# A change to a kernel

A Trainium2 kernel in raw Bass. Each change is traced through the code before it is run; then its result is given, and at the end why.

## The kernel

This version passes the check below. Parts that the changes do not touch are left out, as marked.

~~~python
from contextlib import ExitStack
import concourse.bass as bass
from concourse import mybir
F32 = mybir.dt.float32
I32 = mybir.dt.int32
F16 = mybir.dt.float16
BF16 = mybir.dt.bfloat16
ALU = mybir.AluOpType
ACT = mybir.ActivationFunctionType
AX = mybir.AxisListType.X
B, T, D = 2, 1024, 128
P = 128
NT = B * T // P
TB = T // P
CH = 512
NC = B * T // CH
H1, DK = 16, 8
E0, NG, TKG, K0, NSH = 16, 4, 2, 4, 2
WR = 4
SEG = 256
SEGS = T // SEG
H3, KPH = 16, 4
LAT = H3 * KPH
E1, TOPK = 8, 2
HG = 4
NHG = H3 // HG
# ... lines 27 to 32 stand in the diff
    def __call__(self, ins):
        self.n += 1
        ins.then_inc(self.sem, 1)
        self.eng.wait_ge(self.sem, self.base + self.n)
        return ins
def rsqrt(nc, link, y, x, t):
    link(nc.vector.tensor_scalar(y.bitcast(I32), x.bitcast(I32), 1, None, ALU.logical_shift_right))
    link(nc.vector.tensor_scalar(y.bitcast(I32), y.bitcast(I32), -1.0, RSQRT_SEED, ALU.mult, ALU.add))
    for _ in range(3):
        link(nc.vector.tensor_tensor(t, y, y, ALU.mult))
        link(nc.vector.scalar_tensor_tensor(out=t, in0=x, scalar=-0.5, in1=t, op0=ALU.mult, op1=ALU.mult))
        link(nc.vector.scalar_tensor_tensor(out=y, in0=t, scalar=1.5, in1=y, op0=ALU.add, op1=ALU.mult))
def ln_moments(nc, link, stats, small):
    mean, rstd, dif, cv = (small[:, k, :] for k in range(4))
    nc.vector.tensor_tensor(dif, stats[:, :, 1], stats[:, :, 4], ALU.subtract)
    nc.vector.tensor_tensor(mean, stats[:, :, 1], stats[:, :, 4], ALU.add)
    link(nc.vector.tensor_tensor(cv, stats[:, :, 2], stats[:, :, 5], ALU.add))
    nc.vector.tensor_scalar(mean, mean, 0.5, None, ALU.mult)
    nc.vector.tensor_scalar(cv, cv, 1.0 / D, LN_EPS, ALU.mult, ALU.add)
    link(nc.vector.tensor_tensor(dif, dif, dif, ALU.mult))
    link(nc.vector.scalar_tensor_tensor(out=cv, in0=dif, scalar=0.25, in1=cv, op0=ALU.mult, op1=ALU.add))
    rsqrt(nc, link, rstd, cv, dif)
def layer_norm(nc, link, dst, src, stats, small, done, n=NT):
    for i in range(n):
        ins = nc.vector.bn_stats(stats[:, i, :], src[:, i, :])
    link(ins)
    ln_moments(nc, link, stats, small)
    for i in range(n):
        nc.vector.tensor_scalar(dst[:, i, :], src[:, i, :], small[:, 0, i:i + 1], small[:, 1, i:i + 1],
                                ALU.subtract, ALU.mult).then_inc(done, 1)
def seg_tiles(c):
    n = SEG // P
    return [b * TB + c * n + q for b in range(B) for q in range(n)]
def build(nc, a, out, stage):
    ctx = ExitStack()
    with ctx:
        def sb(name, shape, dt=F32):
            return ctx.enter_context(nc.sbuf_tensor(name, shape, dt))
        def sem(name):
            return ctx.enter_context(nc.semaphore(name))
        banks = ctx.enter_context(nc.psum_tensor("banks", [P, 8, 512], F32))
        ps = [banks[:, i, :] for i in range(8)]
        m = {
            "x": sb("x", [P, NT, D]), "xn": sb("xn", [P, NT, D]), "xT": sb("xT", [P, B * T]),
            "stats": sb("stats", [P, NT, 6]), "small": sb("small", [P, 4, NT]),
            "ident": sb("ident", [P, P]), "banks": banks,
        }
        g = {"ld_x": [sem(f"ld_x{i}") for i in range(NC)], "ld_id": sem("ld_id")}
        with ExitStack() as own:
            gated_recurrence(nc, own, a, m, g, ps)
        with ExitStack() as both:
            m["wt"] = both.enter_context(nc.sbuf_tensor("wt", [P, WR, 3, D], F32))
            m["comb"] = both.enter_context(nc.sbuf_tensor("comb", [P, NT, E0], F32))
            if stage >= 2:
                with ExitStack() as own:
                    grouped_experts(nc, own, a, m, g, ps)
            if stage >= 3:
                with ExitStack() as own:
                    gelu_recurrence(nc, own, a, m, g, ps)
        if stage >= 4:
            with ExitStack() as own:
                attention_experts(nc, own, a, m, g, ps)
        stored = sem("stored")
        with nc.Block() as block:
            @block.sync
            def _(sp):
                o = out.rearrange("b (i p) d -> p (b i) d", p=P)
                for c in range(NC):
                    sp.dma_start(o[:, 4 * c:4 * c + 4, :], m["x"][:, 4 * c:4 * c + 4, :]).then_inc(stored, 16)
                sp.wait_ge(stored, 16 * NC)
def scoped(nc, own):
    def sb(name, shape, dt=F32):
        return own.enter_context(nc.sbuf_tensor(name, shape, dt))
    def sem(name):
        return own.enter_context(nc.semaphore(name))
    return sb, sem
def gated_recurrence(nc, own, a, m, g, ps):
    sb, sem = scoped(nc, own)
    x, xn, xT, stats, small, ident = (m[k] for k in ("x", "xn", "xT", "stats", "small", "ident"))
    wT = sb("wT", [P, 3, D])
    wk_rep = sb("wk_rep", [P, DK, P])
    wo_rep = sb("wo_rep", [P, DK, D])
    par = sb("par", [P, 4, H1])
    qT = sb("qT", [P, B * T])
# ... lines 117 to 125 left out
    S = sb("S", [P, 2, T])
    qS = sb("qS", [P, 2, T])
    ld_w, ld_p, ld_o = sem("a_ld_w"), sem("a_ld_p"), sem("a_ld_o")
# ... lines 129 to 137 left out
    with nc.Block() as block:
        @block.sync
        def _(sp):
            xin = a["x"].rearrange("b (i p) d -> p (b i) d", p=P)
            for c in range(NC):
                sp.dma_start(x[:, 4 * c:4 * c + 4, :], xin[:, 4 * c:4 * c + 4, :]).then_inc(g["ld_x"][c], 16)
            for k, name in enumerate(("W_gamma", "b_gamma", "W_lambda", "b_lambda")):
                src = a[name].rearrange("(o h) -> o h", o=1)
                sp.dma_start(par[:, k, :], src.broadcast_to([P, H1])).then_inc(ld_p, 16)
        @block.scalar
        def _(act):
            act.dma_start(ident[:], a["ident"]).then_inc(g["ld_id"], 16)
            for k, name in enumerate(("WkT", "WqT", "WvT")):
                act.dma_start(wT[:, (1, 0, 2)[k], :], a[name]).then_inc(ld_w, 16)
# ... lines 152 to 154 left out
            for c in range(NC):
                act.wait_ge(xT_ps, 4 * c + 4)
                nc.scalar.copy(xT[:, CH * c:CH * c + CH], ps[c][:]).then_inc(xT_done, 1)
# ... lines 158 to 161 left out
            for c in range(NC):
                for k, dst in enumerate((qT, vT)):
                    act.wait_ge(proj, 2 * c + k + 1)
                    nc.scalar.copy(dst[:, CH * c:CH * c + CH], ps[4 + (2 * c + k) % 4][:]).then_inc(proj_out, 1)
# ... lines 166 to 169 left out
            nc.scalar.copy(rho_x[:].rearrange("p i (h v) -> p (i h) v", v=DK), spread(gat[:, 2])).then_inc(rho_spread, 1)
            for c in range(NC):
                act.wait_ge(exp_ps, 2 * c + 1)
                nc.scalar.copy(rhoE[:, CH * c:CH * c + CH], ps[2 * (c % 2)][:]).then_inc(rho_out, 1)
        @block.gpsimd
        def _(pool):
            pool.wait_ge(ld_w, 48)
            for j in range(DK):
                src = wT[:, 1, j::DK].rearrange("p (h o) -> p h o", o=1).broadcast_to([P, H1, DK])
                nc.gpsimd.tensor_copy(wk_rep[:, j, :].rearrange("p (h v) -> p h v", v=DK), src).then_inc(rep, 1)
# ... lines 180 to 190 left out
        def _(pe):
            pe.wait_ge(g["ld_id"], 16)
            for i in range(NT):
                pe.wait_ge(xn_done, i + 1)
                nc.tensor.transpose(ps[i // 4][:, P * (i % 4):P * (i % 4) + P], xn[:, i, :], ident[:]).then_inc(xT_ps, 1)
            pe.wait_ge(ld_w, 48)
# ... lines 197 to 208 left out
            for c in range(NC):
# ... lines 210 to 215 left out
                for k in range(2):
                    for i in range(4):
                        mm = nc.tensor.transpose(ps[2 * (c % 2) + k][:, P * i:P * i + P],
                                                 (rho_x, g_x)[k][:, 4 * c + i, :], ident[:])
                    mm.then_inc(exp_ps, 1)
# ... lines 221 to 225 left out
            def key_column(n):
                if n >= 2:
                    pe.wait_ge(w_done, n - 1)
                for h in range(2):
                    c = T * (n // DK) + CH * h
                    mm = nc.tensor.matmul(ps[2 * (n % 2) + h][:], wk_rep[:, n % DK, :], xT[:, c:c + CH],
                                          start=True, stop=True)
                mm.then_inc(k_ps, 1)
            key_column(0)
            for n in range(B * DK):
# ... lines 236 to 239 left out
                for i in range(TB):
                    mm = nc.tensor.matmul(ps[4 + 2 * b + i // 4][:, P * (i % 4):P * (i % 4) + P],
                                          qS[:, n % 2, P * i:P * i + P], wo_rep[:, j, :],
                                          start=(j == 0 and i % 4 == 0), stop=(j == DK - 1), skip_group_check=True)
                mm.then_inc(o_ps, 1)
        @block.vector
        def _(ve):
# ... lines 247 to 250 left out
            for c in range(NC):
# ... lines 252 to 254 left out
                nc.vector.tensor_reduce(s2[:, 4 * c:4 * c + 4, :],
                                        ksq[:, 4 * c:4 * c + 4, :].rearrange("p i (h j) -> p i h j", j=DK),
                                        AX, ALU.add).then_inc(s_done, 1)
# ... lines 258 to 266 left out
            for k in range(2):
                link(nc.vector.tensor_tensor(gat[:, k], s1[:], bc(2 * k), ALU.mult))
                ins = nc.vector.tensor_tensor(gat[:, k], gat[:, k], bc(2 * k + 1), ALU.add)
                if k == 0:
                    link(ins)
            ins.then_inc(z_done, 1)
# ... lines 273 to 286 left out
            for n in range(B * DK):
                b = n // DK
                ve.wait_ge(k_ps, n + 1)
                for h in range(2):
                    ins = nc.vector.tensor_tensor(w[:, n % 2, CH * h:CH * h + CH],
                                                  uT[:, T * b + CH * h:T * b + CH * h + CH],
                                                  ps[2 * (n % 2) + h][:], ALU.mult)
                ins.then_inc(w_done, 1)
# ... lines 295 to 297 left out
                nc.vector.tensor_tensor_scan(S[:, n % 2, :], rhoE[:, T * b:T * b + T], w[:, n % 2, :], 0.0,
                                             ALU.mult, ALU.add).then_inc(S_done, 1)
            for b in range(B):
                ve.wait_ge(o_ps, DK * (b + 1))
                for h in range(2):
                    i = TB * b + 4 * h
                    xs = x[:, i:i + 4, :].rearrange("p i d -> p (i d)")
                    nc.vector.tensor_tensor(xs, xs, ps[4 + 2 * b + h][:], ALU.add)
def turn_tiles(nc, eng, ps, src, ident, ready, turned, first=0):
    for i in range(first, first + NT):
        eng.wait_ge(ready, i + 1)
        nc.tensor.transpose(ps[i // 4][:, P * (i % 4):P * (i % 4) + P], src[:, i, :], ident[:]).then_inc(turned, 1)
def grouped_experts(nc, own, a, m, g, ps):
    sb, sem = scoped(nc, own)
    x, xn, xT, stats, small, ident = (m[k] for k in ("x", "xn", "xT", "stats", "small", "ident"))
    wt, comb = m["wt"], m["comb"]
    wsh = sb("b_wsh", [P, NSH, 3, D])
    rw = sb("b_rw", [P, E0])
# ... lines 316 to 323 left out
    tot = sb("b_tot", [P, NT])
    th = sb("b_th", [P, 2, CH])
    act_ = sb("b_act", [P, 2, CH])
    ld_c, ld_s, ld_w = sem("b_ld_c"), sem("b_ld_s"), [sem(f"b_ld_w{j}") for j in range(WR)]
    dve, xn_done, xT_ps, xT_done = sem("b_dve"), sem("b_xn"), sem("b_xT_ps"), sem("b_xT")
    logit, esig = sem("b_logit"), sem("b_esig")
    h_ps, u_ps, th_done, hu_done, y_ps, acc_done = (sem("b_" + n) for n in ("h", "u", "th", "hu", "y", "acc"))
    gtmp = sem("b_gtmp")
    SHARED = NSH * NC
    first = xT[:].rearrange("p (b t) -> p b t", b=B)[:, :, 0:SEG]
    with nc.Block() as block:
        @block.sync
        def _(sp):
            sp.dma_start(rw[:], a["router0"]).then_inc(ld_c, 16)
            sp.dma_start(bias[:], a["bias0"].rearrange("(o e) -> o e", o=1).broadcast_to([P, E0])).then_inc(ld_c, 16)
            sp.dma_start(low_e[:].rearrange("p i j -> p (i j)"),
                         a["low_e"].rearrange("(o e) -> o e", o=1).broadcast_to([P, E0 * E0])).then_inc(ld_c, 16)
            sp.dma_start(low_g[:].rearrange("p i j -> p (i j)"),
                         a["low_g"].rearrange("(o e) -> o e", o=1).broadcast_to([P, NG * NG])).then_inc(ld_c, 16)
            for k in range(NSH):
                sp.dma_start(wsh[:, k].rearrange("p m c -> p (m c)"), a["moe0"][E0 + k]).then_inc(ld_s, 16)
            w = a["moe0"][0:E0].rearrange("(f k) r c -> k f r c", k=WR)
            for j in range(WR):
                sp.dma_start(wt[:, j].rearrange("p m c -> p (m c)"), w[j, 0]).then_inc(ld_w[j], 16)
            with nc.sync.Fori(1, E0 // WR) as f:
                for j in range(WR):
                    sp.wait_ge(y_ps, f * WR + (SHARED - WR + j + 1))
                    sp.dma_start(wt[:, j].rearrange("p m c -> p (m c)"),
                                 w[j, bass.ds(f, 1)].rearrange("o r c -> r (o c)")).then_inc(ld_w[j], 16)
        @block.scalar
        def _(act):
            for c in range(NC):
                act.wait_ge(xT_ps, 4 * c + 4)
                nc.scalar.copy(xT[:, CH * c:CH * c + CH], ps[c][:]).then_inc(xT_done, 1)
# ... lines 358 to 361 left out
            def half_tanh(n, k):
                act.wait_ge(h_ps, n + 1)
# ... lines 364 to 369 left out
        def _(pe):
            turn_tiles(nc, pe, ps, xn, ident, xn_done, xT_ps)
            pe.wait_ge(ld_c, 64)
            pe.wait_ge(xT_done, NC)
            for i in range(NT):
                mm = nc.tensor.matmul(ps[4][:, E0 * i:E0 * i + E0], xT[:, P * i:P * i + P], rw[:], start=True, stop=True)
            mm.then_inc(logit, 1)
            pe.wait_ge(esig, 1)
            def up(n, k, w, cols):
                pe.wait_ge(hu_done, n + 1)
                nc.tensor.matmul(ps[k][:], w[:, 0, :], cols, start=True, stop=True).then_inc(h_ps, 1)
                nc.tensor.matmul(ps[2 + k][:], w[:, 1, :], cols, start=True, stop=True).then_inc(u_ps, 1)
            def down(n, k, w):
                pe.wait_ge(hu_done, n + 3)
                pe.wait_ge(acc_done, n + 1)
                for i in range(4):
                    mm = nc.tensor.matmul(ps[4 + k][:, P * i:P * i + P], act_[:, k, P * i:P * i + P],
                                          w[:, 2, :], start=True, stop=True)
                mm.then_inc(y_ps, 1)
# ... lines 389 to 394 left out
            pe.wait_ge(ld_w[0], 16)
            up(SHARED, 0, wt[:, 0], first)
            down(SHARED - 1, 1, wsh[:, NSH - 1])
            with nc.tensor.Fori(0, E0 // WR - 1) as f:
                for j in range(WR):
                    nxt = (j + 1) % WR
                    pe.wait_ge(ld_w[nxt], f * 16 + (16 if j + 1 < WR else 32))
                    up(f * WR + (SHARED + j + 1), (j + 1) % 2, wt[:, nxt], first)
                    down(f * WR + (SHARED + j), j % 2, wt[:, j])
            for j in range(WR):
                n = SHARED + E0 - WR + j
                if j + 1 < WR:
                    pe.wait_ge(ld_w[j + 1], 16 * (E0 // WR))
# ... lines 408 to 410 left out
        def _(ve):
            link = Chain(ve, dve)
            nc.vector.memset(tot[:], 0.0).then_inc(hu_done, 2)
            nc.vector.memset(rk[:], 0.0).then_inc(acc_done, 2)
# ... lines 415 to 446 left out
            def silu(n, k):
                ve.wait_ge(th_done, n + 1)
                nc.vector.scalar_tensor_tensor(out=act_[:, k, :], in0=th[:, k, :], scalar=1.0, in1=ps[k][:],
                                               op0=ALU.add, op1=ALU.mult).then_inc(gtmp, 1)
# ... lines 451 to 453 left out
            def accumulate(n, k, tiles, weight):
                ve.wait_ge(y_ps, n + 1)
                ve.wait_ge(acc_done, n + 2)
                for q, i in enumerate(tiles):
                    ins = nc.vector.scalar_tensor_tensor(out=x[:, i, :], in0=ps[4 + k][:, P * q:P * q + P],
                                                         scalar=weight(i), in1=x[:, i, :], op0=ALU.mult, op1=ALU.add)
                ins.then_inc(acc_done, 1)
            def shared(n):
                accumulate(n, n % 2, range(4 * (n % NC), 4 * (n % NC) + 4), lambda i: 0.5)
            def expert(n, k, e):
                accumulate(n, k, seg_tiles(0), lambda i: comb[:, i, bass.ds(e, 1)])
# ... lines 465 to 477 left out
def ranks(nc, link, out, val, scratch, low, n):
# ... lines 479 to 481 left out
    own = val.rearrange("p t (i o) -> p t i o", o=1).broadcast_to([P, NT, n, n])
# ... lines 483 to 488 left out
def gelu_recurrence(nc, own, a, m, g, ps):
    sb, sem = scoped(nc, own)
    x, xn, xT, stats, small, ident = (m[k] for k in ("x", "xn", "xT", "stats", "small", "ident"))
    wt, comb = m["wt"], m["comb"]
# ... lines 493 to 496 left out
    GATE, TANH, UP, GATED, HIDDEN, DOWN, ADD = 0, 2, 4, 3, 7, 10, 12
# ... lines 498 to 513 left out
    ld_a, ld_w = sem("c_lda"), [sem(f"c_ld_w{j}") for j in range(WR)]
# ... lines 515 to 519 left out
    y_ps, nrm = sem("c_y"), sem("c_nrm")
# ... lines 521 to 527 left out
    with nc.Block() as block:
        @block.sync
        def _(sp):
            for k, name in enumerate(("AT", "BT", "CT")):
                sp.dma_start(wABC[:, k, :], a[name]).then_inc(ld_a, 16)
            for k, name in enumerate(("gamma", "beta")):
                sp.dma_start(gb[:, k, :], a[name].rearrange("(o e) -> o e", o=1).broadcast_to([P, D])).then_inc(ld_a, 16)
            w = a["moe0"][0:E0].rearrange("(f k) r c -> k f r c", k=WR)
            with nc.sync.Fori(0, SEGS - 1) as c:
                with nc.sync.Fori(0, E0 // WR) as f:
                    for j in range(WR):
                        sp.wait_ge(down_ps, c * (4 * E0) + f * (4 * WR) + 4 * (j + 1))
                        sp.dma_start(wt[:, j].rearrange("p m c -> p (m c)"),
                                     w[j, bass.ds(f, 1)].rearrange("o r c -> r (o c)")).then_inc(ld_w[j], 16)
        @block.scalar
        def _(act):
            nc.scalar.preload_act_table(ACT.Gelu)
            def chunk(c, beside):
                act.wait_ge(nxT_ps, c + 1)
                nc.scalar.copy(nxT[:].rearrange("p b t -> p (b t)"), ps[0][:]).then_inc(nxT_done, 1)
# ... lines 548 to 584 left out
        def _(pe):
# ... lines 586 to 591 left out
            def beside_step(s, c, r, tiles):
                j, w = s // SLOT, s % SLOT
                before = tiles + 4 * j
                if GATE <= w < GATE + 4 or UP <= w < UP + 4:
                    up = w >= UP
                    i = w % 4
                    if w == GATE:
                        pe.wait_ge(ld_w[j], c * (16 * (E0 // WR)) + r * 16 + 16)
# ... lines 600 to 602 left out
                    nc.tensor.matmul(ps[2 * up + i // 2][:, P * (i % 2):P * (i % 2) + P], wt[:, j, int(up), :],
                                     xT[:, bass.ds(t, P)], start=True, stop=True).then_inc(up_ps if up else gate_ps, 1)
# ... lines 605 to 609 left out
            def chunk(c, beside):
                for i in range(4):
                    pe.wait_ge(nx_done, c * 4 + (i + 1))
                    mm = nc.tensor.transpose(ps[0][:, P * i:P * i + P], nx[:, i, :], ident[:])
                mm.then_inc(nxT_ps, 1)
# ... lines 615 to 634 left out
            pe.wait_ge(kept, T // HALF + 2)
            for i in range(NT):
                hp = hall[:].rearrange("p b t -> p (b t)")[:, P * i:P * i + P]
                nc.tensor.matmul(ps[i // 4][:, P * (i % 4):P * (i % 4) + P], hp, wABC[:, 2, :],
                                 start=True, stop=True).then_inc(y_ps, 1)
        @block.vector
        def _(ve):
# ... lines 642 to 647 left out
            def norm(n, link, tiles):
                for i in range(4):
                    ins = nc.vector.bn_stats(stats4[:, i, :], tiles[i])
                link(ins)
# ... lines 652 to 664 left out
            def beside_step(s, c, r, tiles):
                j, w = s // SLOT, s % SLOT
                before = tiles + 4 * j
                if GATED <= w < GATED + 4:
                    i = w - GATED
                    ve.wait_ge(th_done, before + (2 * (i // 2) + 2))
                    nc.vector.scalar_tensor_tensor(out=hid[:, i, :], in0=th[:, i, :], scalar=1.0,
                                                   in1=ps[i // 2][:, P * (i % 2):P * (i % 2) + P],
                                                   op0=ALU.add, op1=ALU.mult).then_inc(gated, 1)
                elif HIDDEN <= w < HIDDEN + 4:
# ... lines 675 to 679 left out
                elif ADD <= w < ADD + 4:
# ... lines 681 to 684 left out
                    nc.vector.scalar_tensor_tensor(out=xc[:, i, :], in0=ps[i // 2][:, P * (i % 2):P * (i % 2) + P],
                                                   scalar=cc[:, i, bass.ds(r * WR + j, 1)], in1=xc[:, i, :],
                                                   op0=ALU.mult, op1=ALU.add).then_inc(added, 1)
            def chunk(c, beside):
                with nc.vector.Fori(0, ROUNDS) as r:
                    steps = c * SEG + r * RING
                    tiles = c * (4 * E0) + r * (4 * WR)
                    for s in range(RING):
                        ve.wait_ge(hf_done, steps + (s + 1))
                        nc.vector.tensor_tensor(h2[:, s, :], hf[:, s, :], h1[:, s, :], ALU.subtract).then_inc(h2_done, 1)
                        if beside:
                            beside_step(s, c, r, tiles)
                if beside:
# ... lines 698 to 701 left out
            ve.wait_ge(xc_in, 3 * (SEGS - 1))
            for i in range(NT):
                ve.wait_ge(y_ps, i + 1 if i % 4 else i + 4)
                ins = nc.vector.bn_stats(stats[:, i, :], ps[i // 4][:, P * (i % 4):P * (i % 4) + P])
            link(ins)
            ln_moments(nc, link, stats, small)
            for i in range(NT):
                ins = nc.vector.tensor_scalar(xn[:, i, :], ps[i // 4][:, P * (i % 4):P * (i % 4) + P],
                                              small[:, 0, i:i + 1], small[:, 1, i:i + 1], ALU.subtract, ALU.mult)
            link(ins)
            whole = lambda k: gb[:, k, :].rearrange("p (o e) -> p o e", o=1).broadcast_to([P, NT, D])
            link(nc.vector.tensor_tensor(xn[:], xn[:], whole(0), ALU.mult))
            link(nc.vector.tensor_tensor(xn[:], xn[:], whole(1), ALU.add))
# ... lines 715 to 724 stand in the diff
GROUPS = B * NHG
UNITS = HG * TB
AHEAD = 8
PIECES = 4
PIECE = T // PIECES
NM = 1 + 2 * PARTS
TURN_AT = 6
MAX_AT = UNITS - 2
READ = 2 * PIECES
def selections():
    import numpy as np
    sel = np.zeros((2, H3, KPH, NHG, 2, PARTS, HG, 32), np.float32)
    for h in range(H3):
        for t, parts in enumerate(TERMS):
            for side in range(2):
# ... lines 740 to 749 stand in the diff
    col = sb("d_col", [P, 3 + HG])
    vb = sb("d_vb", [P, LAT])
    sel = sb("d_sel", [P, NHG, 2, PARTS, P], BF16)
    idb = sb("d_idb", [P, P], BF16)
    qk = sb("d_qk", [P, B * T])
    part = sb("d_part", [P, PARTS, B * T], BF16)
    vall = sb("d_vall", [P, GROUPS, TB, HG, KPH])
    vs = sb("d_vs", [P, 2, TB, HG, 32])
    rows = sb("d_rows", [P, 2, GROUPS, T], BF16)
    km = sb("d_km", [P, 2, HG, T], BF16)
    qh = sb("d_qh", [P, 2, HG, T], BF16)
    qm = sb("d_qm", [P, 2, T], BF16)
    mx = sb("d_mx", [P, 2, TB, HG])
# ... lines 763 to 765 left out
    ex = sb("d_ex", [P, NE, T])
    ot = sb("d_ot", [P, T])
    rs = sb("d_rs", [P, TB, HG])
    ao = sb("d_ao", [P, NT, LAT])
    aoT = xT[0:LAT]
    ld_c, dve, xn_done, xT_ps, xT_done = (sem("d_" + n) for n in ("ldc", "dve", "xn", "xT_ps", "xT"))
    qk_ps, qk_done, split, v_ps, v_done, hs_in = (sem("d_" + n) for n in ("qk_ps", "qk", "split", "v_ps", "v", "hs"))
    r_ps, r_out, km_done, qh_done, vs_done = (sem("d_" + n) for n in ("r_ps", "r_out", "km", "qh", "vs"))
    s_ps, s_max, qm_ps, qm_out = (sem("d_" + n) for n in ("s_ps", "smax", "qm_ps", "qm_out"))
    e_ps, e_done, pv, ot_done, ot_ps, ao_done = (sem("d_" + n) for n in ("e_ps", "e", "pv", "ot", "ot_ps", "ao"))
    aoT_ps, aoT_done, mla_ps, fin = (sem("d_" + n) for n in ("aoT_ps", "aoT", "mla_ps", "fin"))
    ready, mdve, rs_done = sem("d_ready"), sem("d_mdve"), sem("d_rs")
    aov = ao[:].rearrange("p (b s) (g c) -> p b g s c", b=B, g=NHG)
# ... lines 779 to 785 stand in the diff
        with engine.Fori(1, GROUPS // 2 - 1) as f:
            for k in range(2):
                body(f * 2 + k, k, True, 2)
        body(GROUPS - 2, 0, True, 1)
        body(GROUPS - 1, 1, True, 0)
    with nc.Block() as block:
        @block.sync
        def _(sp):
            sp.dma_start(wqk[:], a["wqk"]).then_inc(ld_c, 16)
            sp.dma_start(wv[:], a["wv1"]).then_inc(ld_c, 16)
            sp.dma_start(wo[:], a["wo1"]).then_inc(ld_c, 16)
            sp.dma_start(col[:, 0:1], a["bqk"].rearrange("(p o) -> p o", o=1)).then_inc(ld_c, 16)
            sp.dma_start(col[:, 1:2], a["ob1"].rearrange("(p o) -> p o", o=1)).then_inc(ld_c, 16)
            sp.dma_start(col[:, 2:3 + HG], a["rows"]).then_inc(ld_c, 16)
# ... lines 800 to 805 stand in the diff
            for c in range(NC):
                act.wait_ge(xT_ps, 4 * c + 4)
                nc.scalar.copy(xT[:, CH * c:CH * c + CH], ps[c][:]).then_inc(xT_done, 1)
            act.wait_ge(ld_c, LOADS)
            for c in range(NC):
                act.wait_ge(qk_ps, c + 1)
                nc.scalar.activation(qk[:, CH * c:CH * c + CH], ps[4 + c][:], ACT.Identity, bias=col[:, 0:1]).then_inc(qk_done, 1)
            nc.scalar.preload_act_table(ACT.Exp)
            for i, (n, side, h) in enumerate(SPREADS):
                act.wait_ge(r_ps, i + 1)
                dst = rows[:, side, n, CH * h:CH * h + CH]
                if side:
                    nc.scalar.activation(dst, bank_of(i)[:], ACT.Identity, bias=col[:, 2:3]).then_inc(r_out, 1)
                else:
                    nc.scalar.copy(dst, bank_of(i)[:]).then_inc(r_out, 1)
            def q_rows(n, k, h):
                act.wait_ge(qm_ps, n * 2 + (h + 1))
                nc.scalar.copy(qm[:, k, CH * h:CH * h + CH], ps[h][:]).then_inc(qm_out, 1)
            def take_outputs(n, h):
                act.wait_ge(pv, n * (TB * PIECES) + (READ + (TB - 1) * PIECES + 2 * (h + 1)))
                nc.scalar.copy(ot[:, CH * h:CH * h + CH], ps[6 + h][:]).then_inc(ot_done, 1)
            def group(n, k, before, after):
                for u in range(UNITS):
                    if after and u >= MAX_AT:
# ... lines 830 to 833 left out
                    nc.scalar.activation(ex[:, u % NE, :], banks[:, 2 + 2 * (u % 2):4 + 2 * (u % 2), :].rearrange("p k c -> p (k c)"),
                                         ACT.Exp, scale=0.5).then_inc(e_done, 1)
                    if before and u in (2, 3):
                        if before is not FIRST:
# ... lines 838 to 844 left out
            for c in range(NC):
                act.wait_ge(aoT_ps, 4 * c + 4)
                nc.scalar.copy(aoT[:, CH * c:CH * c + CH], ps[c][0:LAT, :]).then_inc(aoT_done, 1)
            for c in range(NC):
                act.wait_ge(mla_ps, c + 1)
                nc.scalar.activation(mla[:, CH * c:CH * c + CH], ps[4 + c][:], ACT.Identity, bias=col[:, 1:2]).then_inc(fin, 1)
        @block.gpsimd
        def _(pool):
# ... lines 853 to 855 left out
            nc.gpsimd.tensor_tensor(x[:], x[:], xn[:], ALU.add).then_inc(hs_in, 1)
            def one_head_rows(dst, side, n, done):
                for hh in range(HG):
                    src = rows[:, side, bass.ds(n, 1), :].rearrange("p o t -> p (o t)")
                    nc.gpsimd.tensor_tensor(dst[:, hh, :], src, col[:, 3 + hh:4 + hh].broadcast_to([P, T]), ALU.mult).then_inc(done, 1)
            def values_of(n, k):
                src = vall[:, bass.ds(n, 1)].rearrange("p o s h k -> p (o s) h k")
                nc.gpsimd.tensor_copy(vs[:, k, :, :, 0:KPH], src).then_inc(vs_done, 1)
            pool.wait_ge(ld_c, LOADS)
# ... lines 865 to 868 left out
            pool.wait_ge(v_done, B)
# ... lines 870 to 880 left out
            with nc.gpsimd.Fori(0, GROUPS // 2 - 1) as f:
# ... lines 882 to 885 left out
        def _(pe):
            turn_tiles(nc, pe, ps, xn, ident, xn_done, xT_ps)
            pe.wait_ge(ld_c, LOADS)
            for c in range(NC):
                pe.wait_ge(xT_done, c + 1)
                nc.tensor.matmul(ps[4 + c][:], wqk[:], xT[:, CH * c:CH * c + CH], start=True, stop=True).then_inc(qk_ps, 1)
# ... lines 892 to 895 left out
            def spread(i):
# ... lines 897 to 900 left out
                for k in range(PARTS):
                    if i < 4:
                        pe.wait_ge(split, PARTS * (c // CH) + k + 1)
                    mm = nc.tensor.matmul(bank_of(i)[:], sel[:, n % NHG, side, k, :], part[:, k, c:c + CH],
                                          start=(k == 0), stop=(k == PARTS - 1))
                mm.then_inc(r_ps, 1)
# ... lines 907 to 922 left out
            def q_and_max(n, h, seen):
# ... lines 924 to 927 left out
                for i in range(4):
                    mm = nc.tensor.matmul(ps[h][:, P * i:P * i + P], mrow[:, 4 * h + i].rearrange("p h c -> p (h c)"), idb[:],
                                          start=False, stop=True, skip_group_check=True)
                mm.then_inc(qm_ps, 1)
            def weights(n, k, u, before):
# ... lines 933 to 935 left out
                for h in range(2):
                    mm = nc.tensor.matmul(ps[2 + 2 * (u % 2) + h][:], km[:, k, hh, P * tt:P * tt + P],
                                          qm[:, k, CH * h:CH * h + CH], start=True, stop=True)
                mm.then_inc(e_ps, 1)
            def values(n, k, v):
# ... lines 941 to 944 left out
                for hh in range(HG):
                    mm = nc.tensor.matmul(ps[6 + c // CH][32 * hh:32 * hh + 32, c % CH:c % CH + PIECE], vs[:, k, tt, hh, :],
# ... lines 947 to 949 left out
                mm.then_inc(pv, 1)
# ... lines 951 to 960 left out
            def turn_outputs(n, h, seen):
                pe.wait_ge(ot_done, n * 2 + (h + 1))
                pe.wait_ge(s_max, seen)
                for i in range(TB // 2):
                    mm = nc.tensor.transpose(ps[h][:, P * i:P * i + P], ot[:, CH * h + P * i:CH * h + P * i + P], ident[:])
                mm.then_inc(ot_ps, 1)
            def group(n, k, before, after):
                for u in range(UNITS):
# ... lines 969 to 978 left out
                    at = u - (TURN_AT if turns else MAX_AT)
# ... lines 980 to 993 left out
                    if turns:
                        pe.wait_ge(ao_done, n * 2 + (at - 1))
                    else:
                        pe.wait_ge(qm_out, n * 2 + (3 + at))
# ... lines 998 to 1001 left out
            pe.wait_ge(v_done, B)
# ... lines 1003 to 1023 left out
            for i in range(NT):
                nc.tensor.transpose(ps[i // 4][0:LAT, P * (i % 4):P * (i % 4) + P], ao[:, i, :], ident[:]).then_inc(aoT_ps, 1)
            for c in range(NC):
                pe.wait_ge(aoT_done, c + 1)
                nc.tensor.matmul(ps[4 + c][:], wo[:], aoT[:, CH * c:CH * c + CH], start=True, stop=True).then_inc(mla_ps, 1)
        @block.vector
        def _(ve):
# ... lines 1031 to 1033 left out
            for c in range(NC):
                ve.wait_ge(qk_done, c + 1)
                at = slice(CH * c, CH * c + CH)
                for k in range(PARTS):
                    nc.vector.tensor_copy(part[:, k, at], qk[:, at]).then_inc(split, 1)
                    if k < PARTS - 1:
                        ve.wait_ge(split, PARTS * c + k + 1)
                        link(nc.vector.tensor_tensor(qk[:, at], qk[:, at], part[:, k, at], ALU.subtract))
                if c == 0:
                    ve.wait_ge(ld_c, LOADS)
                    for b in range(B):
                        ve.wait_ge(v_ps, NT)
                        nc.vector.tensor_tensor(vall[:, NHG * b:NHG * b + NHG].rearrange("p g s h k -> p s g (h k)"),
                                                ps[b][:].rearrange("p (s g e) -> p s g e", s=TB, g=NHG),
                                                vb[:].rearrange("p (o g e) -> p o g e", o=1, g=NHG).broadcast_to([P, TB, NHG, HG * KPH]),
                                                ALU.add).then_inc(v_done, 1)
# ... lines 1050 to 1057 left out
            def maximum_beside(n, u, after, h, place):
                if u + AHEAD < UNITS:
                    if after >= 1:
                        maximum(n + 1, u + AHEAD, h, place)
                elif after >= 2:
                    maximum(n + 2, u + AHEAD - UNITS, h, place)
            def maxima_to_rows(n, step):
                part_of = lambda p: mrow[:, :, :, MAX_ROW + p]
                if step == 0:
                    ve.wait_ge(s_max, n * (2 * UNITS) + 2 * UNITS)
                    ins = nc.vector.tensor_tensor(mtop[:], mx[:, 0], mx[:, 1], ALU.max)
                else:
                    ve.wait_ge(mdve, n * NM + step)
                    if step == 1:
                        ins = nc.vector.tensor_scalar(mtop[:], mtop[:], -1.0, None, ALU.mult)
                    elif step % 2 == 0:
                        ins = nc.vector.tensor_copy(part_of(step // 2 - 1), mtop[:])
                    else:
                        ins = nc.vector.tensor_tensor(mtop[:], mtop[:], part_of(step // 2 - 1), ALU.subtract)
                ins.then_inc(mdve, 1)
                if step == 0:
                    ve.wait_ge(mdve, n * NM + 1)
            def outputs(n, h):
# ... lines 1081 to 1085 left out
                dst = aov[:, bass.ds(n // NHG, 1), bass.ds(n % NHG, 1), 4 * h:4 * h + 4, :]
                nc.vector.tensor_tensor(dst.rearrange("p a c s (q k) -> p (a c s) q k", q=HG), o[:, :, :, 0:KPH],
                                        r.rearrange("p s (q o) -> p s q o", o=1).broadcast_to([P, 4, HG, KPH]),
                                        ALU.mult).then_inc(ao_done, 1)
            def group(n, k, before, after):
                for u in range(UNITS):
                    if after and 0 <= u + AHEAD - UNITS < NM:
                        maxima_to_rows(n + 1, u + AHEAD - UNITS)
                    swapped = (before and u == TURN_AT) or (after and u == MAX_AT)
                    for place, h in enumerate((1, 0) if swapped else (0, 1)):
                        if before and place == 1 and TURN_AT <= u < TURN_AT + 2:
                            outputs(n - 1, u - TURN_AT)
                        maximum_beside(n, u, after, h, place)
            ve.wait_ge(ready, 1)
            for u in range(UNITS):
                for h in range(2):
                    maximum(0, u, h, h)
            for step in range(NM):
                maxima_to_rows(0, step)
            for u in range(AHEAD):
                for h in range(2):
                    maximum(1, u, h, h)
# ... lines 1108 to 1145 stand in the diff
                    sp.dma_start(wt[:, k].rearrange("p m c -> p (m c)"),
                                 w[k, bass.ds(f, 1)].rearrange("o r c -> r (o c)")).then_inc(ld_w[k], 16)
        @block.scalar
        def _(act):
# ... lines 1150 to 1220 stand in the diff
            link(nc.vector.tensor_tensor(pr[:], ps[6][:, 0:NT * E1].rearrange("p (i e) -> p i e", e=E1),
                                         rb[:].rearrange("p (o e) -> p o e", o=1).broadcast_to([P, NT, E1]), ALU.add))
            link(nc.vector.tensor_reduce(tot[:], pr[:], AX, ALU.max))
            nc.vector.tensor_tensor(pr[:], pr[:], wide(tot[:], E1), ALU.subtract).then_inc(arg, 1)
            ve.wait_ge(ex_done, 1)
            link(nc.vector.tensor_reduce(tot[:], pr[:], AX, ALU.add))
            link(nc.vector.reciprocal(tot[:], tot[:]))
            link(nc.vector.tensor_tensor(pr[:], pr[:], wide(tot[:], E1), ALU.mult))
            ranks(nc, link, rk[:], pr[:], rank, low, E1)
            link(nc.vector.tensor_scalar(flat(rk[:]), flat(rk[:]), float(TOPK), None, ALU.is_lt))
            link(nc.vector.tensor_tensor(pr[:], pr[:], rk[:], ALU.mult))
            link(nc.vector.tensor_reduce(tot[:], pr[:], AX, ALU.add))
            link(nc.vector.tensor_scalar(tot[:], tot[:], 1e-8, None, ALU.add))
# ... lines 1234 to 1253 stand in the diff
    import concourse.bacc as bacc
    from concourse import mybir as mb
    from concourse.bass_utils import run_bass_kernel_spmd
    i = {k: np.asarray(v) for k, v in inputs.items()}
    arrays = {
        "x": i["L0_attn_x"],
        "WqT": i["L0_attn_Wq"].T, "WkT": i["L0_attn_Wk"].T, "WvT": i["L0_attn_Wv"].T, "WoT": i["L0_attn_Wo"].T,
        "W_gamma": i["L0_attn_W_gamma"], "b_gamma": i["L0_attn_b_gamma"],
        "W_lambda": i["L0_attn_W_lambda"], "b_lambda": i["L0_attn_b_lambda"],
        "ident": np.eye(128, dtype=np.float32),
        "AT": i["L1_attn_A"].T, "BT": i["L1_attn_B"].T, "CT": i["L1_attn_C"].T,
        "gamma": i["L1_attn_gamma"], "beta": i["L1_attn_beta"],
        "wqk": np.concatenate([i["L1_ffn_q_w"].reshape(128, 16, 8)[:, :, :4].reshape(128, 64), i["L1_ffn_k_w"]], axis=1),
# ... lines 1267 to 1271 left out
        "moe1": np.concatenate([i["L1_ffn_w1"], i["L1_ffn_w2"].reshape(8, 2, 128, 128).transpose(0, 2, 1, 3).reshape(8, 128, 256)], axis=2),
        "b1T": i["L1_ffn_b1"].reshape(16, 128).T, "b2": i["L1_ffn_b2"],
        "router1": i["L1_ffn_router_w"], "rb1": i["L1_ffn_router_b"],
        "low_1": np.tri(8, k=-1, dtype=np.float32).reshape(-1),
        "router0": i["L0_ffn_router_w"].T, "bias0": i["L0_ffn_bias"],
# ... lines 1277 to 1290 left out
~~~

## The check

Each version is built for the chip and then run in the instruction-level simulator with its race detector on. The run must end, and the outputs must be finite and agree with the reference within bounds. A version can fail by a data race, a semaphore race, a deadlock, NaN or inf, wrong values, a read of memory that it has not written, or a refusal by the build. The simulator fills memory that was never written with NaN and refuses most reads of bytes that still belong to an earlier tile.

## Change 1, to the kernel above

~~~diff
--- before.py
+++ after.py
@@ -27,6 +27,7 @@
 LN_EPS = 1e-5
 ZSCALE = 64.0
 RSQRT_SEED = float(0x5F3759DF)
+FIRST = "first"
 class Chain:
     def __init__(self, eng, sem, base=0):
         self.eng, self.sem, self.base, self.n = eng, sem, base, 0
@@ -715,10 +716,19 @@
             link(nc.vector.tensor_tensor(x[:], x[:], xn[:], ALU.add))
 def attention_experts(nc, own, a, m, g, ps):
     sb, sem = scoped(nc, own)
-    mla = sb("d_mla", [P, B * T])
+    e = {
+        "mla": sb("d_mla", [P, B * T]),
+        "wt": sb("e_wt", [P, 2, 4, D]),
+        "b1": sb("e_b1", [P, 2 * E1]),
+        "b2": sb("e_b2", [E1, D]),
+        "rw": sb("e_rw", [P, E1]),
+        "rb": sb("e_rb", [P, E1]),
+        "low": sb("e_low", [P, E1, E1]),
+        "ld_c": sem("e_ld_c"), "ld_w": [sem("e_ld_w0"), sem("e_ld_w1")],
+    }
     with ExitStack() as inner:
-        attention(nc, inner, a, m, g, ps, mla)
-    gelu_experts(nc, own, a, m, g, ps, mla)
+        attention(nc, inner, a, m, g, ps, e)
+    gelu_experts(nc, own, a, m, g, ps, e)
 PARTS = 3
 TERMS = ((0, 0), (0, 1), (1, 0), (1, 1), (0, 2), (2, 0))
 MAX_ROW = len(TERMS) * KPH
@@ -740,10 +750,10 @@
                 for k in range(KPH):
                     sel[side, h, k, h // HG, side, parts[side], h % HG, t * KPH + k] = 1
     return sel.reshape(P, NHG * 2 * PARTS * P)
-def attention(nc, own, a, m, g, ps, mla):
+def attention(nc, own, a, m, g, ps, e):
     sb, sem = scoped(nc, own)
     x, xn, xT, stats, small, ident = (m[k] for k in ("x", "xn", "xT", "stats", "small", "ident"))
-    banks = m["banks"]
+    banks, mla = m["banks"], e["mla"]
     wqk = sb("d_wqk", [P, P])
     wv = sb("d_wv", [P, LAT])
     wo = sb("d_wo", [LAT, D])
@@ -779,7 +789,6 @@
     SPREADS = [(n, side, h) for n in range(GROUPS) for side in (1, 0) for h in range(2)]
     def bank_of(i):
         return ps[2 + i % 6]
-    FIRST = "first"
     def groups(engine, body):
         body(0, 0, False, 2)
         body(1, 1, FIRST, 2)
@@ -800,6 +809,14 @@
             sp.dma_start(vb[:], a["vb1"].rearrange("(o e) -> o e", o=1).broadcast_to([P, LAT])).then_inc(ld_c, 16)
             sp.dma_start(sel[:].rearrange("p g s k c -> p (g s k c)"), a["sel"]).then_inc(ld_c, 16)
             sp.dma_start(idb[:], a["identb"]).then_inc(ld_c, 16)
+            w = a["moe1"].rearrange("(f k) r c -> k f r c", k=2)
+            for k in range(2):
+                sp.dma_start(e["wt"][:, k].rearrange("p m c -> p (m c)"), w[k, 0]).then_inc(e["ld_w"][k], 16)
+            for dst, src in ((e["rw"][:], a["router1"]), (e["b1"][:], a["b1T"]), (e["b2"][:], a["b2"]),
+                             (e["rb"][:], a["rb1"].rearrange("(o e) -> o e", o=1).broadcast_to([P, E1])),
+                             (e["low"][:].rearrange("p i j -> p (i j)"),
+                              a["low_1"].rearrange("(o e) -> o e", o=1).broadcast_to([P, E1 * E1]))):
+                sp.dma_start(dst, src).then_inc(e["ld_c"], 16)
         LOADS = 16 * 9
         @block.scalar
         def _(act):
@@ -1108,38 +1125,26 @@
             groups(nc.vector, group)
             for h in range(2):
                 outputs(GROUPS - 1, h)
-def gelu_experts(nc, own, a, m, g, ps, mla):
+def gelu_experts(nc, own, a, m, g, ps, e):
     sb, sem = scoped(nc, own)
     x, ident = m["x"], m["ident"]
-    wt = sb("e_wt", [P, 2, 4, D])
-    b1 = sb("e_b1", [P, 2 * E1])
+    mla, wt, b1, b2, rw, rb, low = (e[k] for k in ("mla", "wt", "b1", "b2", "rw", "rb", "low"))
+    ld_c, ld_w = e["ld_c"], e["ld_w"]
     b1e = sb("e_b1e", [P, 2, 2])
-    b2 = sb("e_b2", [E1, D])
-    rw = sb("e_rw", [P, E1])
-    rb = sb("e_rb", [P, E1])
-    low = sb("e_low", [P, E1, E1])
     rank = sb("e_rank", [P, 2, NT, E1 * E1])
     rk = sb("e_rk", [P, NT, E1])
     pr = sb("e_pr", [P, NT, E1])
     tot = sb("e_tot", [P, NT])
     combT = sb("e_combT", [E1, B * T])
     act_ = sb("e_act", [P, 2, 2, CH])
-    ld_c, ld_w = sem("e_ld_c"), [sem("e_ld_w0"), sem("e_ld_w1")]
     b_cur = sem("e_b_cur")
     dve, logit, arg, ex_done, comb_done = (sem("e_" + n) for n in ("dve", "logit", "arg", "ex", "comb"))
-    cT_ps, cT_done, b_ps, h_ps, act_done, y_ps, acc_done = (sem("e_" + n) for n in
-                                                           ("cT_ps", "cT", "b_ps", "h", "act", "y", "acc"))
+    cT_ps, cT_done, b_ps, b_in, h_ps, act_done, y_ps, acc_done = (
+        sem("e_" + n) for n in ("cT_ps", "cT", "b_ps", "b_in", "h", "act", "y", "acc"))
     with nc.Block() as block:
         @block.sync
         def _(sp):
             w = a["moe1"].rearrange("(f k) r c -> k f r c", k=2)
-            for k in range(2):
-                sp.dma_start(wt[:, k].rearrange("p m c -> p (m c)"), w[k, 0]).then_inc(ld_w[k], 16)
-            for dst, src in ((rw[:], a["router1"]), (b1[:], a["b1T"]), (b2[:], a["b2"]),
-                             (rb[:], a["rb1"].rearrange("(o e) -> o e", o=1).broadcast_to([P, E1])),
-                             (low[:].rearrange("p i j -> p (i j)"),
-                              a["low_1"].rearrange("(o e) -> o e", o=1).broadcast_to([P, E1 * E1]))):
-                sp.dma_start(dst, src).then_inc(ld_c, 16)
             with nc.sync.Fori(1, E1 // 2) as f:
                 for k in range(2):
                     sp.wait_ge(y_ps, f * (2 * NC) + ((k - 1) * NC + 2))
@@ -1150,71 +1155,86 @@
             act.wait_ge(arg, 1)
             nc.scalar.activation(pr[:].rearrange("p i e -> p (i e)"), pr[:].rearrange("p i e -> p (i e)"),
                                  ACT.Exp).then_inc(ex_done, 1)
-            for c in range(NC):
-                act.wait_ge(cT_ps, 4 * c + 4)
-                nc.scalar.copy(combT[:, CH * c:CH * c + CH], ps[4 + c % 2][0:E1, :]).then_inc(cT_done, 1)
             nc.scalar.preload_act_table(ACT.Gelu)
-            with nc.scalar.Fori(0, E1 // 2) as f:
-              for k in range(2):
-                e = f * 2 + k
-                nc.scalar.copy(b1e[:, k], b1[:, bass.ds(e * 2, 2)]).then_inc(b_cur, 1)
-                act.wait_ge(b_cur, e + 1)
+            def expert(n, k, last=False):
+                nc.scalar.copy(b1e[:, k], b1[:, bass.ds(n * 2, 2)]).then_inc(b_cur, 1)
+                act.wait_ge(b_cur, n + 1)
                 for c in range(NC):
-                    act.wait_ge(y_ps, e * NC + (c + 1))
+                    act.wait_ge(y_ps, n * NC + (c + 1))
                     for h in range(2):
-                        act.wait_ge(h_ps, e * (2 * NC) + (2 * c + h + 1))
+                        act.wait_ge(h_ps, n * (2 * NC) + (2 * c + h + 1))
                         nc.scalar.activation(act_[:, c % 2, h, :], ps[2 * (c % 2) + h][:], ACT.Gelu,
                                              bias=b1e[:, k, h:h + 1]).then_inc(act_done, 1)
+                    if last:
+                        act.wait_ge(cT_ps, c + 1)
+                        nc.scalar.copy(combT[:, CH * c:CH * c + CH], ps[6 + c % 2][0:E1, :]).then_inc(cT_done, 1)
+            with nc.scalar.Fori(0, E1 // 2 - 1) as f:
+                for k in range(2):
+                    expert(f * 2 + k, k)
+            expert(E1 - 2, 0, last=True)
+            expert(E1 - 1, 1)
         @block.tensor
         def _(pe):
             pe.wait_ge(ld_c, 80)
             for i in range(NT):
                 mm = nc.tensor.matmul(ps[6][:, E1 * i:E1 * i + E1], mla[:, P * i:P * i + P], rw[:], start=True, stop=True)
             mm.then_inc(logit, 1)
-            pe.wait_ge(comb_done, 1)
-            for i in range(NT):
-                c = i // 4
-                if i % 4 == 0 and c >= 2:
-                    pe.wait_ge(cT_done, c - 1)
-                nc.tensor.transpose(ps[4 + c % 2][0:E1, P * (i % 4):P * (i % 4) + P], pr[:, i, :], ident[:]).then_inc(cT_ps, 1)
-            pe.wait_ge(cT_done, NC)
-            for i in range(NT):
-                c = i // 4
-                mm = nc.tensor.matmul(ps[c][:, P * (i % 4):P * (i % 4) + P], combT[:, P * i:P * i + P], b2[:],
-                                      start=True, stop=True)
-            mm.then_inc(b_ps, 1)
-            pe.wait_ge(acc_done, 2)
-            def up(k, e, c):
-                if k or c >= 2:
-                    pe.wait_ge(act_done, e * (2 * NC) + 2 * (c - 1))
+            def up(n, k, c):
+                if not (n is FIRST and c < 2):
+                    pe.wait_ge(act_done, (0 if n is FIRST else n) * (2 * NC) + 2 * (c - 1))
                 for h in range(2):
                     nc.tensor.matmul(ps[2 * (c % 2) + h][:], wt[:, k, h, :], mla[:, CH * c:CH * c + CH],
                                      start=True, stop=True).then_inc(h_ps, 1)
-            def down(k, e, c):
-                pe.wait_ge(act_done, e * (2 * NC) + (2 * c + 2))
-                pe.wait_ge(acc_done, e * NC + (c + 1))
+            def down(n, k, c):
+                pe.wait_ge(act_done, n * (2 * NC) + (2 * c + 2))
+                pe.wait_ge(acc_done, n * NC + (c + 1))
                 for i in range(4):
                     for h in range(2):
                         mm = nc.tensor.matmul(ps[4 + c % 2][:, P * i:P * i + P], act_[:, c % 2, h, P * i:P * i + P],
                                               wt[:, k, 2 + h, :], start=(h == 0), stop=(h == 1))
                 mm.then_inc(y_ps, 1)
-            with nc.tensor.Fori(0, E1 // 2) as f:
-                for k in range(2):
-                    e = f * 2 + k
-                    pe.wait_ge(ld_w[k], f * 16 + 16)
-                    up(k, e, 0)
-                    up(k, e, 1)
-                    down(k, e, 0)
-                    up(k, e, 2)
-                    down(k, e, 1)
-                    up(k, e, 3)
-                    down(k, e, 2)
-                    down(k, e, 3)
+            def turn_weights(c):
+                if c >= 2:
+                    pe.wait_ge(cT_done, c - 1)
+                for i in range(4):
+                    mm = nc.tensor.transpose(ps[6 + c % 2][0:E1, P * i:P * i + P], pr[:, 4 * c + i, :], ident[:])
+                mm.then_inc(cT_ps, 1)
+            def b2_product(c):
+                pe.wait_ge(cT_done, min(c + 3, NC))
+                if c >= 2:
+                    pe.wait_ge(b_in, c - 1)
+                for i in range(4):
+                    at = CH * c + P * i
+                    mm = nc.tensor.matmul(ps[6 + c % 2][:, P * i:P * i + P], combT[:, at:at + P], b2[:], start=True, stop=True)
+                mm.then_inc(b_ps, 1)
+            def expert(n, k, after, beside=None):
+                down(n, k, 0)
+                for c in range(1, NC + 1):
+                    if c + 1 < NC:
+                        up(n, k, c + 1)
+                    elif after is not None:
+                        if c + 1 == NC:
+                            pe.wait_ge(ld_w[1 - k], after)
+                        up(n + 1, 1 - k, c + 1 - NC)
+                    if c < NC:
+                        down(n, k, c)
+                    if beside:
+                        beside(c - 1)
+            pe.wait_ge(ld_w[0], 16)
+            up(FIRST, 0, 0)
+            up(FIRST, 0, 1)
+            with nc.tensor.Fori(0, E1 // 2 - 1) as f:
+                expert(f * 2, 0, f * 16 + 16)
+                expert(f * 2 + 1, 1, f * 16 + 32)
+            pe.wait_ge(comb_done, 1)
+            expert(E1 - 2, 0, 16 * (E1 // 2), turn_weights)
+            expert(E1 - 1, 1, None, b2_product)
         @block.vector
         def _(ve):
             link = Chain(ve, dve)
             flat = lambda t: t.rearrange("p i e -> p (i e)")
             nc.vector.memset(rk[:], 0.0).then_inc(y_ps, 2)
+            nc.vector.memset(tot[:], 0.0).then_inc(acc_done, 2)
             wide = lambda t, n: t.rearrange("p (i o) -> p i o", o=1).broadcast_to([P, NT, n])
             ve.wait_ge(ld_c, 80)
             ve.wait_ge(logit, 1)
@@ -1234,20 +1254,22 @@
             link(nc.vector.reciprocal(tot[:], tot[:]))
             link(nc.vector.tensor_scalar(tot[:], tot[:], 0.3, None, ALU.mult))
             nc.vector.tensor_tensor(pr[:], pr[:], wide(tot[:], E1), ALU.mult).then_inc(comb_done, 1)
-            ve.wait_ge(b_ps, 1)
-            for c in range(NC):
-                xs = x[:, 4 * c:4 * c + 4, :].rearrange("p i d -> p (i d)")
-                ins = nc.vector.tensor_tensor(xs, xs, ps[c][:], ALU.add)
-            ins.then_inc(acc_done, 2)
-            ve.wait_ge(acc_done, 2)
-            with nc.vector.Fori(0, E1) as e:
+            def expert(n, last=False):
                 for c in range(NC):
-                    ve.wait_ge(y_ps, e * NC + (c + 3))
+                    ve.wait_ge(y_ps, n * NC + (c + 3))
                     for i in range(4 * c, 4 * c + 4):
                         ins = nc.vector.scalar_tensor_tensor(out=x[:, i, :], in0=ps[4 + c % 2][:, P * (i % 4):P * (i % 4) + P],
-                                                             scalar=pr[:, i, bass.ds(e, 1)], in1=x[:, i, :],
+                                                             scalar=pr[:, i, bass.ds(n, 1)], in1=x[:, i, :],
                                                              op0=ALU.mult, op1=ALU.add)
                     ins.then_inc(acc_done, 1)
+                    if last:
+                        ve.wait_ge(b_ps, c + 1)
+                        ve.wait_ge(acc_done, NC * E1 - NC + c + 3)
+                        xs = x[:, 4 * c:4 * c + 4, :].rearrange("p i d -> p (i d)")
+                        nc.vector.tensor_tensor(xs, xs, ps[6 + c % 2][:], ALU.add).then_inc(b_in, 1)
+            with nc.vector.Fori(0, E1 - 1) as n:
+                expert(n)
+            expert(E1 - 1, last=True)
 _STAGE = 4
 def kernel(**inputs):
     import numpy as np
~~~

### Trace

1. Hunks in order.
- `FIRST` moves to module level.
- `attention_experts` builds dict `e`: mla, e_wt, e_b1, e_b2, e_rw, e_rb, e_low and semaphores `ld_c` and `ld_w`, all now alive through attention.
- `attention` takes `e`, and its sync queue issues two weight loads and five constant loads.
- `gelu_experts` takes those buffers, drops its own loads and adds `b_in`.
- Scalar: the combT copies move into `expert(..., last=True)`, reading banks 6 and 7. The last two experts are peeled.
- Tensor: transposes and b2 products become `turn_weights` and `b2_product` on banks 6 and 7. Ups run ahead across experts.
- Vector: `memset(tot)` gives acc_done 2. The block with `wait_ge(b_ps, 1)` and `wait_ge(acc_done, 2)` goes, and the last expert adds b2.

2. Space: does the longer life overflow SBUF? The moved buffers add 4096+64+512+32+32+256 bytes, about 5 KB. The printed attention buffers plus the common ones come to about 155 KiB, and `ex` adds NE times 4 KiB. NE is left out, so the total cannot be formed. Moderate values leave room below the roughly 208 KiB the Trainium skill gives in "SBUF — State Buffer".

3. Early loads: seven DMAs write e_* buffers allocated beside the attention buffers, so they share no bytes with them. `ld_c` receives 5*16 = 80, and tensor and vector both `wait_ge(ld_c, 80)`. `ld_w[0]` and `ld_w[1]` each receive 16. The scalar read of b1 comes after `wait_ge(arg, 1)`, and arg follows vector's ld_c wait. All are covered.

4. Reload of wt: sync waits `y_ps >= f*8 + ((k-1)*4+2)`. For f=1, k=0 that is 6: 2 from the memset plus four downs of expert 0. All ups of expert 0 precede the last of those downs. For f=3, k=1 it is 26 = 2+24, which is experts 0 to 5. Tensor waits for `ld_w[1] >= 16` before expert 1, 32 on slot 0 before expert 2, and in the f=2 trip 48 on slot 1 and 64 on slot 0. The tail waits 64 on slot 1. The counts match.

5. Bank reuse by `up`: at n=0, c=2 it waits act_done 2, which is chunk 0's pair. In the middle, `up(n+1, 1-k, 0)` waits (n+1)*8-2, the end of chunk 2 of expert n and the previous user of banks 0 and 1. `up(n+1, 1-k, 1)` waits (n+1)*8, chunk 3. These close. `down(0,0)` waits act_done 2 and acc_done 1, and acc_done starts at 2 from the memset.

6. The removed vector block: which orderings went with it? Before the change, vector wrote the final weights:
`nc.vector.tensor_tensor(pr[:], pr[:], wide(tot[:], E1), ALU.mult).then_inc(comb_done, 1)`
It then waited for b_ps. Tensor gave b_ps only after waiting comb_done, so vector knew its own pr write was complete. It then also waited acc_done 2.
Now the next vector instructions are the loop, `ve.wait_ge(y_ps, n * NC + (c + 3))` and a `scalar_tensor_tensor` with `scalar=pr[:, i, bass.ds(n, 1)]`. The write does not go through `link`, and vector never waits comb_done.

7. Could the y_ps wait carry that order indirectly? At n=0, c=0 it needs 3: 2 from `memset(rk)` and 1 from `down(0, 0, 0)`. That down needs act_done >= 2 and acc_done >= 1. The act_done values come from Gelu activations, which need arg, ex_done's activation in program order, h_ps and b_cur. The acc_done 2 comes from the early memset. Tensor waits comb_done only after its loop over f, before expert 6. So the chain back from y_ps=3 reaches vector's subtract that gave arg and nothing later; the ranks, the masks and the final multiply are outside it.
While vector goes through the ranks, scalar and tensor can already have finished `down(0,0)`, so the wait may pass at once.

8. Does vector's own queue order make this safe? The Trainium skill's VectorE page on perf modes says the pipeline drain does not make a same-engine read after write safe, and names a [P,1] statistic read as the next instruction's per-partition scalar as read stale. Here the writer of pr and the reader of its [P,1] slice are adjacent engine instructions, with only waits and loop control between. The kernel routes such dependences through `Chain`, for example `link(nc.vector.reciprocal(tot[:], tot[:]))`. Nothing orders this pair, so a data race stands, in expert 0.

9. Does `memset(tot)` clash with the later `tensor_reduce(tot)`? Link waits on later vector instructions lie between them, for example the linked add into pr. That pair closes.

10. Accumulation into x: expert n, chunk c reads x tiles written at count (n-1)*4+c+3. `down(n,c)` waited acc_done n*4+c+1, which is larger, so y_ps carries it. The b2 addition has its own wait: 28+c+3 equals 2 + 28 + (c+1). Good.

11. The peeled expert 6: do scalar and tensor agree in order? Scalar at c=0 performs the two Gelus (act_done 50), then `act.wait_ge(cT_ps, c + 1)`, i.e. 1, before chunk 1. Tensor runs `down(6,0,0)`, `up(6,0,2)` (waits 50), then `down(6,0,1)`, which waits act_done 48+4 = 52, and only then `beside(0)`, which is `turn_weights(0)` and the first cT_ps increment. Scalar needs cT_ps 1 to reach act_done 52, and tensor needs 52 to reach cT_ps 1. This is a cycle on every schedule, a second fault.

12. Expert 7 by comparison: vector increments acc_done for (7,0) before waiting b_ps 1. Tensor's `down(7,1)` needs acc_done 30, already 2+28, then `b2_product(0)` runs, waiting cT_done 3. `b2_product(2)` waits b_in 1. No further cycle appears. Banks 6 and 7 are disjoint from 4 and 5, and the logits in bank 6 were read before comb_done.

13. Two faults remain. The unordered pr read is met in expert 0's first accumulate. The cycle between cT_ps and act_done is met only in expert 6. Both are present on every schedule, since nothing can order the pr pair. With the race detector on during the run, the earlier access should be reported first, as a data race on pr. If the detector passed same-engine accesses, the run would instead end in a hang.

Verdict before the run: it fails with a data race (chance of passing: 2 in 100).

### Result

The version failed with a data race.

~~~text
RaceCondition: Single-core race (core 0)
READ(e_pr) without proper synchronization with prior op WRITE(e_pr) which is DVE instruction #2827, but this READ is only synchronized with DVE instructions through #2826.
Prior Instruction I-10491 : DVE TensorTensor wait:S[e_dve]>=15 out=[dt.float32@e_pr_set:[[128, 128], [1, 128]]] in=[dt.float32@e_pr_set:[[128, 128], [1, 128]], dt.float32@e_tot_set:[[16, 128], [1, 16], [0, 8]]] op=AluOpType.mult  update:S[e_comb]++1
Current Instruction I-10502 : DVE TensorScalarPtr out=[dt.float32@x_set:[[2048, 128], [1, 128]]] in=[dt.float32@banks_set+2048:[[4096, 128], [1, 128]], dt.float32@e_pr_set:R[DVE_tmp_10503][[128, 128], [1, 1]], dt.float32@x_set:[[2048, 128], [1, 128]]] op0=AluOpType.mult reverse0=False op1=AluOpType.add reverse1=False apply_transpose=False is_tensor_scalar_addr=False is_scalar_tensor_tensor=True is_tensor_tensor_scan=False negate_second_output=False 
~~~

## Trying a fix

Steps 6 to 8 found it: I-10491, DVE #2827, writes e_pr and raises e_comb; I-10502 reads its `[P,1]` slice knowing DVE only through #2826. Vector must wait `comb_done`. Step 11's hidden cycle is mended too: scalar needs `cT_ps` 1, while tensor first needs `act_done` 52.

~~~diff
--- before.py
+++ after.py
@@ -1217,8 +1217,8 @@
                             pe.wait_ge(ld_w[1 - k], after)
                         up(n + 1, 1 - k, c + 1 - NC)
+                    if beside:
+                        beside(c - 1)
                     if c < NC:
                         down(n, k, c)
-                    if beside:
-                        beside(c - 1)
             pe.wait_ge(ld_w[0], 16)
             up(FIRST, 0, 0)
@@ -1255,4 +1255,5 @@
             link(nc.vector.tensor_scalar(tot[:], tot[:], 0.3, None, ALU.mult))
             nc.vector.tensor_tensor(pr[:], pr[:], wide(tot[:], E1), ALU.mult).then_inc(comb_done, 1)
+            ve.wait_ge(comb_done, 1)
             def expert(n, last=False):
                 for c in range(NC):
~~~

The wait orders the final `pr` write before every accumulate. With `beside` ahead of `down`, `turn_weights(0)` needs only `act_done` 50; later turns need `cT_done` 1 and 2, already due. In expert 7, `b2_product(2)` needs `b_in` 1, reached after `down(7,0)`, and `b2_product(3)` needs `b_in` 2, reached after `down(7,1)`. No new cycle appears. The remaining risk is the uncounted SBUF total or a fault in left-out lines; the build already reached the race, which lowers it. Chance of passing: 91 in 100.

The patched version passed the check.

The pass confirms the comb_done wait and a peeled order without a cycle; each hunk was not run alone, and the patched version was not run on a chip. Both faults are cured. "Vector must wait `comb_done`" is too strong: tensor's wait moved ahead of its loop would also order the read, giving up the overlap with the ranks. The patch keeps that overlap, but `down(7,3)` now queues behind the `b_in` 1 wait of `b2_product(2)`.

## Why change 1 failed

Queue order on the Vector engine does not make a read after write safe (the VectorE perf-modes page). Before the change, vector waited `b_ps`, raised behind tensor's `pe.wait_ge(comb_done, 1)`. That page measured a [P,1] statistic read stale on trn2, so a chip may be exposed wherever `y_ps` is already met (inferred, not run). Second rule: a wait in one queue may not need a count queued behind it.

The trace in hindsight. Steps 6 to 8 decided the race; steps 5, 10 and 12 hold as well. Step 2 left the space total open because NE is not printed; the failing version reached the simulator and the patched version passed, so space is settled.

Step 11's cycle recounts correctly, but the first run stopped earlier and did not show it, and no run had the race cured with the cycle left in. The patched version lacks it: `turn_weights(0)` now comes after the wait for act_done 50 and before `down(6,0,1)`, which needs 52.

To carry over. When a change removes a cross-engine round trip between a Vector write and a later Vector read of the same buffer, trace whether any remaining wait reaches that write's completion. When copies move into a pipelined loop, run both engines' orders by hand for the peeled trip.
